# A change to a kernel

A Trainium2 kernel in raw Bass. Each change is traced through the code before it is run; then its result is given, and at the end why.

## The inputs

From the reference program:

~~~python
kernel_name = 'mk_adj_ffn_d1_adj_r2_0653f6'
~~~

The reference program's inputs, by name, type and shape:

~~~text
x: float32 [8, 1024, 128]
adj: float32 [8, 1024, 1024]
L0_gnn_w_se: float32 [3, 128]
L0_gnn_b_se: float32 [3]
L0_gnn_conv1_w: float32 [128, 128, 1]
L0_gnn_bn1_g: float32 [128]
L0_gnn_bn1_b: float32 [128]
L0_gnn_bn1_m: float32 [128]
L0_gnn_bn1_v: float32 [128]
L0_gnn_conv2_w: float32 [128, 128, 17]
L0_gnn_bn2_g: float32 [128]
L0_gnn_bn2_b: float32 [128]
L0_gnn_bn2_m: float32 [128]
L0_gnn_bn2_v: float32 [128]
L0_gnn_w_msg: float32 [128, 128]
L0_gnn_b_msg: float32 [128]
L0_gnn_w_ih: float32 [384, 256]
L0_gnn_b_ih: float32 [384]
L0_gnn_w_hh: float32 [384, 128]
L0_gnn_b_hh: float32 [384]
L0_ffn_attention_mask: float32 [8, 1, 1, 2048]
L0_ffn_wr: float32 [128, 1]
L0_ffn_br: float32 [1]
L0_ffn_w1: float32 [128, 512]
L0_ffn_b1: float32 [512]
L0_ffn_w2: float32 [512, 128]
L0_ffn_b2: float32 [128]
~~~

## The kernel

This version passes the check below. Parts that the changes do not touch are left out, as marked.

~~~python
from contextlib import ExitStack
import numpy as np
import concourse.bass as bass
from concourse import mybir
F32 = mybir.dt.float32
F32R = mybir.dt.float32r
BF16 = mybir.dt.bfloat16
U32, I32 = mybir.dt.uint32, mybir.dt.int32
ALU = mybir.AluOpType
ACT = mybir.ActivationFunctionType
P = 128
B = 8
N = 1024
T = N // P
D = 128
HALF = 512
NH = N // HALF
TH = HALF // P
K2 = 17
KO = K2 // 2
# ... lines 21 to 27 stand in the diff
S = 3
EPS = 1e-5
KEEP = N // 2 - 1
NE, NA = 2, 4
NX = 4
ROW = 2 * D + 2
R_W, R_AT = 2 * D, 2 * D + 1
# ... lines 35 to 43 stand in the diff
def constants():
    c = np.zeros((P, N_CONST), np.float32)
    c[:, C_ID:C_ID + P] = np.eye(P)
    c[:, C_TRI:C_TRI + P] = np.tril(np.ones((P, P)), -1)
# ... lines 48 to 61 left out
V_BIH, V_BHH, V_F1, V_F2, V_BR, V_BSE, V_MSG = 8, 11, 14, 18, 19, 20, 21
V_WR = V_MSG + D
N_LOADED = V_WR + D
# ... lines 65 to 70 stand in the diff
N_W = W_F2
def rows_of_embedding(a):
    r = np.zeros((P,) + a.shape[1:], a.dtype)
# ... lines 74 to 77 left out
def lay_out(i):
    g = {k.split("_", 1)[1]: np.asarray(v) for k, v in i.items() if k.startswith("L0_")}
    vecs = [g["gnn_bn1_g"], g["gnn_bn1_b"], g["gnn_bn1_m"], g["gnn_bn1_v"],
            g["gnn_bn2_g"], g["gnn_bn2_b"], g["gnn_bn2_m"], g["gnn_bn2_v"],
            *g["gnn_b_ih"].reshape(3, D), *g["gnn_b_hh"].reshape(3, D),
            *g["ffn_b1"].reshape(HT, D), g["ffn_b2"], np.repeat(g["ffn_br"], P),
            rows_of_embedding(g["gnn_b_se"])]
    vec = np.concatenate([np.stack(vecs, 1), np.tile(g["gnn_b_msg"], (P, 1)),
                          np.tile(g["ffn_wr"].T, (P, 1))], 1)
    ih = g["gnn_w_ih"].reshape(3, D, 2, D).transpose(3, 0, 2, 1).reshape(D, 6 * D)
    hh = g["gnn_w_hh"].reshape(3, D, D).transpose(2, 0, 1).reshape(D, 3 * D)
    f2 = g["ffn_w2"].reshape(HT, P, D).transpose(1, 0, 2).reshape(P, HT * D)
# ... lines 90 to 96 stand in the diff
    with ctx:
        def sb(name, shape, dt=F32):
            return ctx.enter_context(nc.sbuf_tensor(name, shape, dt))
        def bank(name):
            return ctx.enter_context(nc.psum_tensor(name, [P, HALF], F32))
        def sem(name):
            return ctx.enter_context(nc.semaphore(name))
        def f32(ap):
            return ap.bitcast(F32)
# ... lines 106 to 110 left out
        vec = sb("vec", [P, N_VEC])
        def col(k, n=1):
            return vec[:, k:k + n]
# ... lines 114 to 124 stand in the diff
        st = sb("st", [P, 2, T, 6])
        psum, pdif, pvar, nmean = (sb(n, [P, T]) for n in ("psum", "pdif", "pvar", "nmean"))
# ... lines 127 to 131 left out
        xT = sb("xT", [P, 2, N])
        xTH = sb("xTH", [P, 2, N], F32R)
# ... lines 134 to 149 stand in the diff
        gn = sb("gn", [P, NH, HALF])
        E = tr
# ... lines 152 to 158 stand in the diff
             [xflat[:, (HT + j) * HALF:(HT + j + 1) * HALF] for j in range(2)] + [xT[:, 0, half_] for half_ in
                                                                                  (slice(0, HALF), slice(HALF, N))]]
        Y = wk[:, :].rearrange("p (q n) -> p q n", q=2)
        O = xn[:, :, :].rearrange("p (q c) d -> p q c d", q=2)
        R = sb("R", [P, 2, T, ROW])
# ... lines 164 to 178 stand in the diff
        C0, C1 = bank("C0"), bank("C1")
        Db, Mb, Nb, Cb = (D0, D1), (M0, M1), (N0, N1), (C0, C1)
        w_in, c2_in, cst_in = sem("w_in"), sem("c2_in"), sem("cst_in")
# ... lines 182 to 186 left out
        prep_pool, prep_dve = sem("prep_pool"), sem("prep_dve")
        wH_ok, wL_ok = sem("wH_ok"), sem("wL_ok")
# ... lines 189 to 198 stand in the diff
        part1, part2 = sem("part1"), sem("part2")
        stats2, rstd2_ok = sem("stats2"), sem("rstd2_ok")
        c2_ps, xcH_ok, xcL_ok = sem("c2_ps"), sem("xcH_ok"), sem("xcL_ok")
        d_ps, exp_ok, k_ps, A_ok, nm_ps = (sem("d_ps"), sem("exp_ok"), sem("k_ps"), sem("A_ok"),
                                           sem("nm_ps"))
# ... lines 204 to 206 left out
        q1_ok, q2_ok, d_ok, e_ok, o_ok = (sem("q1_ok"), sem("q2_ok"), sem("d_ok"), sem("e_ok"),
                                          sem("o_ok"))
        back_ps, x1_ok = sem("back_ps"), sem("x1_ok")
# ... lines 210 to 217 left out
        f1_ps, g_ok, f2_in = sem("f1_ps"), sem("g_ok"), sem("f2_in")
# ... lines 219 to 224 left out
        def wait(eng, s, b, per, k):
            v = b * per + k
            if not isinstance(v, int) or v > 0:
                eng.wait_ge(s, v)
# ... lines 229 to 236 left out
        def half(h):
            return slice(h * HALF, (h + 1) * HALF)
# ... lines 239 to 241 left out
        out_rows = out.rearrange("b n d -> (b n) d")
# ... lines 243 to 256 stand in the diff
                if b > 1:
                    sp.wait_ge(x_in[b % 2], 16 * (b // 2))
                sp.dma_start(xall[:, b % NX, :, :], x_v[b]).then_inc(x_in[b % 2], 16)
            def load_adj(b):
                sp.wait_ge(k_ps, NU * b)
                sp.dma_start(adjb[:, :, :], adj_v[b]).then_inc(adj_in, 16)
            def load_adj0(t0, t1, pieces):
                if pieces:
                    sp.wait_ge(wL_ok, pieces)
                sp.dma_start(adjb[:, t0:t1, :], adj_v[0][:, t0:t1]).then_inc(adj0_in, 16)
# ... lines 267 to 271 left out
            def load_sel(b):
                sp.wait_ge(sel_out[b % 2], 16 * T * (b // 2 + 1))
                if b == 0:
                    sp.wait_ge(blank_out, 16 * B)
                if b >= NXS:
                    o_ = b - NXS
                    sp.wait_ge(out_done[o_ % 2], 16 * TH * (o_ // 2 + 1))
                sp.dma_start(Xs[:, b % NXS, :, :], sel[b].rearrange("(c p) r -> p c r", p=P)).then_inc(
                    sel_in[b % NXS], 16)
            for h, landed in ((0, x0_in), (1, x_in[0])):
                hs = slice(h * TH, (h + 1) * TH)
                sp.dma_start(xall[:, 0, hs, :], x_v[0][:, hs]).then_inc(landed, 16)
            sp.dma_start(cst[:, :], const).then_inc(cst_in, 16)
            sp.dma_start(vec[:, 0:N_LOADED], vectors).then_inc(vec_in, 16)
            sp.dma_start(raw_w[:, 0:W_IH], weights[:, 0:W_IH]).then_inc(w_in, 16)
            sp.dma_start(raw_c2, conv2_w).then_inc(c2_in, 16)
            sp.dma_start(wmsg[:, :], weights[:, W_MSG:W_MSG + D]).then_inc(wmsg_in, 16)
# ... lines 289 to 299 stand in the diff
            for b in range(B):
# ... lines 301 to 303 left out
                        load_x(b + NX - 1)
# ... lines 305 to 311 stand in the diff
                load_sel(b)
            for q in range(2):
                sp.wait_ge(base_out[q], 16 * (B // 2))
                sp.wait_ge(out_done[q], 16 * TH * (B // 2))
        @block.gpsimd
        def _(pool):
            nc.gpsimd.memset(col(V_EXP, T), -0.5).then_inc(prep_pool, 1)
# ... lines 319 to 322 left out
            def statistics(b, k, stats, part, done, rs, nm):
                s_, per = st[:, k, :, :], 5
# ... lines 325 to 349 left out
            def products(b, q):
                pool.wait_ge(xn2_ok, b + 1)
                wait(pool, rank_ok, b - 1, T, T)
                for h in range(NH):
                    ts = slice(h * TH, (h + 1) * TH)
                    nc.gpsimd.tensor_tensor(W[:, half(h)].rearrange("p (t d) -> p t d", t=TH), R[:, q, ts, 0:D],
                                            wr.unsqueeze(1).broadcast_to([P, TH, D]), ALU.mult).then_inc(prod_ok, 1)
            def inv_std2():
                pool.wait_ge(agg, 2)
                nc.gpsimd.tensor_tensor(rstd2[:, B - 1, :], ve[:, :], col(V_EXP, T), ALU.pow).then_inc(rstd2_ok, 1)
            inv_std(0)
# ... lines 361 to 366 stand in the diff
                pool.wait_ge(prep_pool, 2 + 2 * n)
                nc.gpsimd.tensor_tensor(col(tt), col(tt), col(V_EXP), ALU.pow).then_inc(prep_pool, 1)
# ... lines 369 to 388 left out
            def rows_home(b, p):
                pool.wait_ge(base_out[p], 16 * (b // 2 + 1))
                for c in range(TH):
                    pool.wait_ge(O_ok, TH * b + c + 1)
                    at = Xs[:, b % NXS, c, R_AT:R_AT + 1].bitcast(U32)
# ... lines 394 to 420 stand in the diff
                    products(b - 1, 1 - q)
# ... lines 422 to 441 left out
        def _(act):
            def relu_conv1(b):
                for h in range(NH):
                    at = slice(PH + h * HALF // 2, PH + (h + 1) * HALF // 2)
# ... lines 446 to 471 stand in the diff
                    wait(act, sH_ok, b, NH, h + 1)
                    nc.scalar.activation(U[:, hs], f32(sH[:, hs]), ACT.Identity, bias=mask(U_ONE),
                                         scale=mask(U_HI)).then_inc(UV0_ok, 1)
                    nc.scalar.activation(V[:, hs], f32(sH[:, hs]), ACT.Identity, bias=mask(V_ONE),
                                         scale=mask(V_HI)).then_inc(UV0_ok, 1)
            def relu_msg(b):
                for h in range(NH):
                    wait(act, mb_ok, b, NH, h + 1)
# ... lines 480 to 497 stand in the diff
                    if t % TH == TH - 1:
                        i.then_inc(xn_ok, 1)
            def normalise2(b, q, ts):
                if ts[0] == 0:
                    wait(act, rstd2_ok, b, 1, 1)
                    wait(act, x1_ok, b, NH, NH)
# ... lines 504 to 506 left out
                for t in ts:
                    i = nc.scalar.activation(R[:, q, t, 0:D], xall[:, b % NX, t, :], ACT.Identity,
                                             bias=nmr2[:, b, t:t + 1], scale=rstd2[:, b, t:t + 1])
                if ts[-1] == T - 1:
                    i.then_inc(xn2_ok, 1)
# ... lines 512 to 517 stand in the diff
                    if b > 0 and u in N2_AT:
# ... lines 519 to 538 left out
            def gates(b, h):
# ... lines 540 to 542 left out
                nc.scalar.activation(ga[:, h, :], nh[:, :], ACT.Identity, bias=col(V_NHB),
                                     scale=0.5).then_inc(ga_ok, 1)
# ... lines 545 to 548 left out
            def candidate(b, h):
                wait(act, q2_ok, b, NH, h + 1)
                wait(act, back_ps, b - 1, NH, NH)
                nc.scalar.activation(gn[:, h, :], ga[:, h, :], ACT.Tanh, bias=col(V_BIH + 2)).then_inc(gn_ok, 1)
            nc.scalar.preload_act_table(ACT.Exp)
            act.wait_ge(w_in, 16)
            def hi_of_weights(n):
                raw, dst = PIECES[n]
# ... lines 557 to 578 stand in the diff
                exps(b)
# ... lines 580 to 589 left out
            def gelu(b, p, j):
# ... lines 591 to 593 left out
                nc.scalar.activation(g[p][j], up_banks[(HT * b + j) % LU][:, :], ACT.Gelu_apprx_tanh,
                                     bias=col(V_F1 + j)).then_inc(g_ok, 1)
# ... lines 596 to 624 left out
        def _(dve):
            TS, TT, STT = nc.vector.tensor_scalar, nc.vector.tensor_tensor, nc.vector.scalar_tensor_tensor
# ... lines 627 to 664 left out
            def parameters():
# ... lines 666 to 674 left out
                small(TS(col(V_GB, 2), col(V_GB, 2), 0.5, None, ALU.mult), False)
                small(TS(col(V_NHB), col(V_BHH + 2), 0.5, None, ALU.mult), False)
                assert n_dve == N_PARAM
            def lo_of_weights(n):
                raw, dst = PIECES[n]
                dve.wait_ge(wH_ok, n + 1)
# ... lines 681 to 690 stand in the diff
                    wait(dve, xT_ok, b, NH, h + 1)
# ... lines 692 to 707 stand in the diff
                STT(ga[:, h, :], tr[:, h, :], 1.0, ga[:, h, :], ALU.add, ALU.mult).then_inc(q1_ok, 1)
                wait(dve, q1_ok, b, NH, h + 1)
                wait(dve, gate_ps, b, 8, 4 * h + 4)
                TT(ga[:, h, :], ga[:, h, :], ni[:, :], ALU.add).then_inc(q2_ok, 1)
            def blend(b, h):
                wait(dve, d_ok, b, NH, h + 1)
                wait(dve, tz_ok, b, NH, h + 1)
                STT(ga[:, h, :], tz[:, h, :], 1.0, ga[:, h, :], ALU.add, ALU.mult).then_inc(e_ok, 1)
                wait(dve, e_ok, b, NH, h + 1)
                STT(gn[:, h, :], ga[:, h, :], 0.5, gn[:, h, :], ALU.mult, ALU.add).then_inc(o_ok, 1)
            def add_msg_bias(b):
                for h in range(NH):
                    wait(dve, m_ps, b, NH, h + 1)
                    if h == 0:
# ... lines 722 to 733 stand in the diff
                    wait(dve, UV0_ok, b, 2 * NH, 2 * h + 2)
                    STT(U[:, hs], f32(sL[:, hs]), mask(U_LO), f32(U[:, hs]), ALU.mult, ALU.add).then_inc(UV_ok, 1)
                    STT(V[:, hs], f32(sL[:, hs]), mask(V_LO), f32(V[:, hs]), ALU.mult, ALU.add).then_inc(UV_ok, 1)
            def state_to_nodes(b, bank_):
                for h in range(NH):
                    wait(dve, back_ps, b, NH, h + 1)
                    xs = xall[:, b % NX, h * TH:(h + 1) * TH, :]
                    TT(xs, xs, bank_[h][:, :].rearrange("p (t d) -> p t d", t=TH), ALU.add).then_inc(x1_ok, 1)
            def conv_sum(b, k):
                wait(dve, c2_ps, b, 2, k + 1)
                wait(dve, pre_ok, b, 2, k + 1)
                hs = half(k)
# ... lines 746 to 759 stand in the diff
                    wait(dve, nmH_ok, b, NH, h + 1)
                    TT(nmL[:, half(h)], Nb[h][:, :], f32(nmH[:, half(h)]), ALU.subtract).then_inc(nmL_ok, 1)
            def node_weights(b, q):
                wait(dve, prod_ok, b, NH, NH)
                nc.vector.tensor_reduce(wv[:, :], W[:, :].rearrange("p (t d) -> p t d", t=T), mybir.AxisListType.X,
                                        ALU.add).then_inc(dot_ok, 1)
                wait(dve, dot_ok, b, 1, 1)
# ... lines 767 to 773 stand in the diff
                    wait(dve, ridx_ok, b - 1, NH, NH)
                else:
                    TS(junk[:, k, 0:t * P], W[:, 0:t * P], w, None, ALU.is_ge, ALU.add,
                       accum_out=acc[:, 0, t:t + 1])
                TS(junk[:, k, t * P:N], W[:, t * P:], w, None, ALU.is_gt, ALU.add, accum_out=acc[:, 1, t:t + 1])
                i = STT(junk[:, k, N:], W[:, t * P:(t + 1) * P], w, tril, ALU.is_equal, ALU.mult,
                        accum_out=acc[:, 2, t:t + 1])
                i.then_inc(rank_ok, 1)
            def indices(b, q, h):
# ... lines 783 to 788 left out
                TT(ridx[:, q, ts], acc[:, 0, ts], acc[:, 1, ts], ALU.add).then_inc(ridx_ok, 1)
# ... lines 790 to 793 left out
            lo_of_weights(0)
# ... lines 795 to 823 stand in the diff
                    indices(b - 2, q, 1)
                conv_sum(b, 0)
                for u in range(NU):
# ... lines 827 to 935 left out
        def _(pe):
            MM, TR = nc.tensor.matmul, nc.tensor.transpose
            def three(out_, wgt, hi, lo, start, stop):
                MM(out_, wgt(0), hi, start=start, stop=False)
                MM(out_, wgt(0), lo, start=False, stop=False)
                return MM(out_, wgt(1), hi, start=False, stop=stop)
# ... lines 942 to 947 left out
            def conv1(b, q):
                wait(pe, q2_ok, b - 1, NH, 1)
                for h in range(NH):
                    wait(pe, xTL_ok, b, NH, h + 1)
                    three(Db[h][:, :], weight(W_C1), xTH[:, q, half(h)], xTL[:, q, half(h)],
                          True, True).then_inc(c1_ps, 1)
            def embedding(b, q):
                wait(pe, tz_ok, b - 1, NH, 1)
                for h in range(NH):
                    three(Mb[h][:, :], weight(W_SE), xTH[:, q, half(h)], xTL[:, q, half(h)],
                          True, True).then_inc(s_ps, 1)
            def messages(b, q):
                if b == 0:
# ... lines 961 to 996 stand in the diff
                    wait(pe, o_ok, b, NH, NH)
                    for k in range(TH):
                        i = TR(bank_[h][:, k * P:(k + 1) * P], gn[:, h, k * P:(k + 1) * P], ident)
                    i.then_inc(back_ps, 1)
            def row_of_weights(b, q, h, bank_):
# ... lines 1002 to 1006 left out
            def front(b, u):
                t, h = divmod(u, NH)
                if u == 0:
                    wait(pe, UV_ok, b, 2 * NH, 2 * NH)
                    if b == 0:
                        pe.wait_ge(adj0_in, 48)
                    else:
                        wait(pe, adj_in, b, 16, 0)
                    wait(pe, msg_ok, b, NH, NH)
                    wait(pe, s_ok, b, 2 * NH, 2 * NH)
# ... lines 1017 to 1029 stand in the diff
                    if b > 0 and u == row_at(b) + 1:
                        wait(pe, y2_ok, b, 2, 2)
                        for h in range(NH):
                            row_of_weights(b - 1, 1 - q, h, Cb[h])
                    if u == NU + 1 and not last:
                        wait(pe, exp_ok, b, NU, NU)
# ... lines 1036 to 1048 stand in the diff
                def wh(gate):
                    return weight(W_HH + gate * D)
                if isinstance(b, int) and b == 0:
                    pe.wait_ge(wL_ok, len(PIECES))
                if h == 0:
                    wait(pe, A_ok, b, NU, NU)
# ... lines 1055 to 1062 left out
            def gru_rest(b, h, q, parts, last):
                r, z, ni, nh, X, XC, NM, wi, wh = parts
# ... lines 1065 to 1074 left out
                three(r[:, :], wi(0, 1), *NM, False, True).then_inc(gate_ps, 1)
                three(z[:, :], wi(1, 1), *NM, False, True).then_inc(gate_ps, 1)
                three(ni[:, :], wi(2, 1), *NM, False, True).then_inc(gate_ps, 1)
            pe.wait_ge(cst_in, 16)
            nodes_to_features(0)
            pe.wait_ge(wL_ok, 1)
            def step(b, q, first, last):
                conv1(b, q)
# ... lines 1083 to 1092 stand in the diff
                    gru_rest(b, h, q, gru(b, h, q), last)
            over_batches(pe, step)
            def sel_to_features(b):
                pe.wait_ge(sel_in[b % NXS], 16 * (b // NXS + 1))
                if b == 0:
                    pe.wait_ge(q2_ok, NH * (B - 1) + 1)
# ... lines 1099 to 1170 left out
def kernel(**inputs):
# ... lines 1172 to 1175 left out
    vectors, weights, conv2_w = lay_out(inputs)
# ... lines 1177 to 1186 left out
~~~

## The check

Each version is built for the chip and then run in the instruction-level simulator with its race detector on. The run must end, and the outputs must be finite and agree with the reference within bounds. A version can fail by a data race, a semaphore race, a deadlock, NaN or inf, wrong values, a read of memory that it has not written, or a refusal by the build. The simulator fills memory that was never written with NaN and refuses most reads of bytes that still belong to an earlier tile.

## Change 1, to the kernel above

~~~diff
--- before.py
+++ after.py
@@ -21,7 +21,11 @@
 KE = KO + 1
 PAD = K2 // 2
 PH = PAD // 2
-LP = HALF + PAD
+LP = HALF + PAD + 2
+LZ = HALF + PAD + 1
+Q = HALF // 2
+LQ = Q + PH
+KQ = KO // 2
 HID = 4 * D
 HT = HID // D
 NU = T * NH
@@ -35,9 +39,8 @@
 NXS = 7
 LAG = 3
 W_AT, W_LAST = 11, 10
-SPLIT = 1
 N2_AT = (1, 2, 3, 5)
-EARLY = {3: 0, 5: 1, 7: 2}
+EARLY = {3: 0, 7: 1, 11: 2}
 C_ID, C_TRI, C_MASK = 0, P, 2 * P
 U_HI, U_LO, U_ONE, V_HI, V_LO, V_ONE = range(6)
 N_CONST = 2 * P + 6
@@ -65,6 +68,11 @@
 V_SC1, V_SC2, V_SH1, V_SH2, V_T1, V_T2, V_GB, V_NHB, V_EXP = (
     N_LOADED + k for k in (0, 1, 2, 3, 4, 5, 6, 8, 9))
 N_VEC = V_EXP + T
+T_S, T_SC, T_WEC, T_WOC = 0, KO, KO + KQ, KO + 2 * KQ
+T_WE = KO + 3 * KQ
+T_WO = T_WE + KE
+N_TAP = T_WO + KO
+N_SUM = T_WE
 W_C1, W_SE, W_MSG, W_IH = 0, D, 2 * D, 3 * D
 W_HH, W_F1 = W_IH + 6 * D, W_IH + 9 * D
 W_F2 = W_F1 + HID
@@ -90,7 +98,8 @@
     wall = np.concatenate([g["gnn_conv1_w"][:, :, 0].T, rows_of_embedding(g["gnn_w_se"]).T,
                            g["gnn_w_msg"].T, ih, hh, g["ffn_w1"], f2], 1)
     taps = g["gnn_conv2_w"].transpose(1, 2, 0)
-    conv2 = np.concatenate([taps[:, 0::2], taps[:, 1::2]], 1).reshape(D, K2 * D)
+    conv2 = np.concatenate([taps[:, 0:K2 - 1:4], taps[:, 2:K2 - 1:4], taps[:, K2 - 1:],
+                            taps[:, 1::4], taps[:, 3::4]], 1).reshape(D, K2 * D)
     return vec, wall, conv2
 def build(nc, x, adj, vectors, weights, conv2_w, const, out):
     ctx = ExitStack()
@@ -114,11 +123,10 @@
         bmsg = col(V_MSG, D)
         wr = col(V_WR, D)
         wall = sb("wall", [P, 2, N_W], F32R)
-        wc2 = sb("wc2", [P, 2, (KO + K2) * D], F32R)
+        wc2 = sb("wc2", [P, 2, N_TAP * D], F32R)
         def weight(at):
             return lambda k: wall[:, k, at:at + D]
         xall = sb("xall", [P, NX, T, D])
-        wf2 = sb("wf2", [P, HT, D])
         wmsg = sb("wmsg", [P, D])
         adjb = sb("adjb", [P, T, N])
         xn = sb("xn", [P, T, D])
@@ -134,16 +142,14 @@
         xTL = sb("xTL", [P, 2, N], F32R)
         wk = sb("wk", [P, N])
         hab = sb("hab", [P, 2, LP])
-        bH = sb("bH", [P, LP], F32R)
-        bL = sb("bL", [P, LP], F32R)
-        ef = sb("ef", [P, 4, LP], F32R)
-        sH = sb("sH", [P, N], F32R)
-        sL = sb("sL", [P, N], F32R)
+        zR = sb("zR", [P, 2, 2, 3, LQ], F32R)
         U = sb("U", [P, N], F32R)
         V = sb("V", [P, N], F32R)
-        xc = ef[:, :, PH:PH + HALF]
-        nmH, nmL = sH, sL
+        zflat = zR[:, :, :, :, :].rearrange("p k z r m -> p k (z r m)")
+        xc = zflat[:, :, 6 * LQ - N:]
+        nmH, nmL = V, U
         msgF = sb("msgF", [P, T, D])
+        wf2 = msgF[:, 0:HT, :]
         tr = sb("tr", [P, NH, HALF])
         tz = sb("tz", [P, NH, HALF])
         ga = sb("ga", [P, NH, HALF])
@@ -152,7 +158,7 @@
         A = [tz[:, 0, :], tz[:, 1, :], ga[:, 0, :], ga[:, 1, :]]
         flat = adjb[:, :, :].rearrange("p t n -> p (t n)")
         raw_w, raw_c2 = flat[:, 0:N_W], flat[:, N_W:N_W + K2 * D]
-        raw_s = flat[:, N_W + K2 * D:N_W + (K2 + KO) * D]
+        raw_s = flat[:, N_W + K2 * D:N_W + (K2 + N_SUM) * D]
         Xs = flat[:, 0:NXS * TH * ROW].rearrange("p (s c r) -> p s c r", s=NXS, c=TH)
         xflat = xall[:, :, :, :].rearrange("p s t d -> p (s t d)")
         g = [[xflat[:, j * HALF:(j + 1) * HALF] for j in range(HT)],
@@ -164,15 +170,21 @@
         W = sb("W", [P, N])
         junk = sb("junk", [P, 2, N + P], BF16)
         efF = junk[:, :, :].rearrange("p k n -> p (k n)").bitcast(F32)
-        eF, fF = efF[:, 0:HALF], efF[:, HALF:N + 1]
+        eF, fF = efF[:, 0:LZ], efF[:, LP:LP + LZ]
+        scratch = tr[:, :, :].rearrange("p h n -> p (h n)")
+        EF1 = scratch[:, 0:2 * LQ]
+        EF3 = EF1
+        EF2 = xn[:, :, :].rearrange("p t d -> p (t d)")[:, 0:2 * LQ]
+        C1S = scratch[:, N - Q:N]
         G1 = tz[:, 0, :]
+        GS = (tz[:, 1, :], ga[:, 1, :])
         acc = sb("acc", [P, 3, T])
         wv = sb("wv", [P, T])
         blank = sb("blank", [1, ROW])
         ridx = sb("ridx", [P, 2, T], U32)
         sel = [nc.dram_tensor(f"sel{b}", (HALF, ROW), F32).ap() for b in range(B)]
         N_PARAM = 10
-        T0_TAPS, T0_FREE = N_W // N, -(-(N_W + (K2 + KO) * D) // N)
+        T0_TAPS, T0_FREE = N_W // N, -(-(N_W + (K2 + N_SUM) * D) // N)
         D0, D1 = bank("D0"), bank("D1")
         M0, M1 = bank("M0"), bank("M1")
         N0, N1 = bank("N0"), bank("N1")
@@ -189,10 +201,10 @@
         stats1, rstd_ok, xn_ok = sem("stats1"), sem("rstd_ok"), sem("xn_ok")
         mom1, mom2, agg = sem("mom1"), sem("mom2"), sem("agg")
         xT_ps, xT_ok, xTH_ok, xTL_ok = sem("xT_ps"), sem("xT_ok"), sem("xTH_ok"), sem("xTL_ok")
-        sum_w = sem("sum_w")
-        c1_ps, ab_ok, bH_ok, bL_ok = sem("c1_ps"), sem("ab_ok"), sem("bH_ok"), sem("bL_ok")
-        ef_ok, efH_ok, efL_ok = sem("ef_ok"), sem("efH_ok"), sem("efL_ok")
-        g1_ps, g1_ok, pre_ok, y2_ok = sem("g1_ps"), sem("g1_ok"), sem("pre_ok"), sem("y2_ok")
+        sum_w, pair_w = sem("sum_w"), sem("pair_w")
+        c1_ps, ab_ok, z_ok, zH_ok, zL_ok = sem("c1_ps"), sem("ab_ok"), sem("z_ok"), sem("zH_ok"), sem("zL_ok")
+        p1_ps, c1s_ok, g1_ok, gs_ok = sem("p1_ps"), sem("c1s_ok"), sem("g1_ok"), sem("gs_ok")
+        cc_ps, pre_ok, y2_ok = sem("cc_ps"), sem("pre_ok"), sem("y2_ok")
         s_ps, s_ok, sH_ok, sL_ok = sem("s_ps"), sem("s_ok"), sem("sH_ok"), sem("sL_ok")
         UV0_ok, UV_ok = sem("UV0_ok"), sem("UV_ok")
         m_ps, mb_ok, msg_ok = sem("m_ps"), sem("mb_ok"), sem("msg_ok")
@@ -243,14 +255,33 @@
         def scattered(q, b):
             wait_sel, wait_base = 16 * T * (b // 2), 16 * (b // 2)
             return (sel_out[q], wait_sel), (base_out[q], wait_base)
-        PIECES = [(raw_w[:, 0:W_IH], wall[:, :, 0:W_IH]), (raw_c2, wc2[:, :, KO * D:]),
-                  (raw_s, wc2[:, :, 0:KO * D]), (raw_w[:, W_IH:], wall[:, :, W_IH:])]
+        def taps(at, n):
+            return slice(at * D, (at + n) * D)
+        PIECES = [(raw_w[:, 0:W_IH], wall[:, :, 0:W_IH]),
+                  (raw_s[:, taps(T_S, T_WEC)], wc2[:, :, taps(T_S, T_WEC)]),
+                  (raw_s[:, taps(T_WEC, 2 * KQ)], wc2[:, :, taps(T_WEC, 2 * KQ)]),
+                  (raw_c2, wc2[:, :, taps(T_WE, K2)]), (raw_w[:, W_IH:], wall[:, :, W_IH:])]
+        TAPS_IN = 4
+        RAW_E, RAW_LAST, RAW_O = raw_c2[:, taps(0, KO)], raw_c2[:, taps(KO, 1)], raw_c2[:, taps(KE, KO)]
+        ZB, ZEF1, ZE, ZEF2, ZF, ZEF3 = range(1, 7)
+        NZ = 6
+        EF1_AT, E_AT, F_AT, EF2_AT, EF3_AT = range(1, 6)
+        def phase(ap, s, n=LQ):
+            return ap[:, s:s + 2 * n - 1:2]
+        def odd_row(z):
+            return zR[:, :, z, 0, :]
+        def diff_rows(z):
+            return zflat[:, :, (3 * z + 1) * LQ:(3 * z + 3) * LQ]
         def parity(ap, k):
             return ap.rearrange("p (m two) -> p two m", two=2)[:, k, :]
         def xc_parity(k, p):
-            return ef[:, k:k + 2, PH:PH + HALF].rearrange("p h (m two) -> p h two m", two=2)[:, :, p, :]
-        def in_halves(ap):
-            return ap.rearrange("p (h m) -> p h m", h=NH)
+            return xc[:, k, :].rearrange("p (r s two) -> p two s r", s=2, two=2)[:, p, :, :]
+        def x_parity(ap, p):
+            return ap.rearrange("p (r s two) -> p two s r", s=2, two=2)[:, p, :, :]
+        def phases(ap):
+            return ap.rearrange("p (s r) -> p s r", s=2)
+        def on_phases(ap):
+            return ap.unsqueeze(1).broadcast_to([P, 2, Q])
         @block.sync
         def _(sp):
             def load_x(b):
@@ -289,11 +320,10 @@
             load_x(1)
             sp.dma_start(raw_w[:, W_IH:], weights[:, W_IH:N_W]).then_inc(w2_in, 16)
             load_adj0(T0_FREE, T, 0)
-            load_adj0(T0_TAPS, T0_FREE, 3)
-            load_adj0(0, T0_TAPS, 4)
+            load_adj0(T0_TAPS, T0_FREE, TAPS_IN)
+            load_adj0(0, T0_TAPS, TAPS_IN + 1)
             for b in range(2, NX):
                 load_x(b)
-            sp.dma_start(wf2[:, :, :], weights[:, N_W:].rearrange("p (j d) -> p j d", d=D)).then_inc(f2_in, 16)
             sp.wait_ge(blank_ok, 2)
             for b in range(B):
                 sp.dma_start(sel[b][HALF - 1:HALF, :], blank[:, :]).then_inc(blank_out, 16)
@@ -305,7 +335,10 @@
                 if b < B - 1:
                     load_adj(b + 1)
             sp.wait_ge(k_ps, NU * B)
-            for b in range(NXS):
+            load_sel(0)
+            sp.wait_ge(nm_ps, NU * B)
+            sp.dma_start(wf2[:, :, :], weights[:, N_W:].rearrange("p (j d) -> p j d", d=D)).then_inc(f2_in, 16)
+            for b in range(1, NXS):
                 load_sel(b)
             store_base(B - 1)
             for b in range(NXS, B):
@@ -361,6 +394,11 @@
             nc.gpsimd.memset(blank[:, 0:R_AT], 0.0).then_inc(blank_ok, 1)
             nc.gpsimd.iota(blank[:, R_AT:R_AT + 1].bitcast(I32), [[1, 1]], base=B * N,
                            channel_multiplier=0).then_inc(blank_ok, 1)
+            pool.wait_ge(c2_in, 16)
+            nc.gpsimd.tensor_tensor(raw_s[:, taps(T_WEC, KQ)], RAW_E[:, 0:KQ * D], RAW_E[:, KQ * D:],
+                                    ALU.add).then_inc(pair_w, 1)
+            nc.gpsimd.tensor_tensor(raw_s[:, taps(T_WOC, KQ)], RAW_O[:, 0:KQ * D], RAW_O[:, KQ * D:],
+                                    ALU.add).then_inc(pair_w, 1)
             pool.wait_ge(vec_in, 16)
             for n, (vv, tt) in enumerate(((V_V1, V_T1), (V_V2, V_T2))):
                 nc.gpsimd.tensor_scalar(col(tt), col(vv), EPS, None, ALU.add).then_inc(prep_pool, 1)
@@ -394,27 +432,44 @@
                     nc.gpsimd.indirect_dma_start(
                         out_rows, bass.IndirectOffsetOnAxis(ap=at, axis=0), O[:, p, c, :], None,
                         bounds_check=B * N - 1, oob_is_err=False).then_inc(out_done[p], 16)
+            def phase_differences(ef, z):
+                nc.gpsimd.tensor_tensor(ef[:, 0:LQ], phase(z, 0), phase(z, 1), ALU.subtract)
+                nc.gpsimd.tensor_tensor(ef[:, LQ:2 * LQ], phase(z, 2), phase(z, 1), ALU.subtract).then_inc(z_ok, 1)
+            def differences_of_b(b):
+                wait(pool, ab_ok, b, NH, NH)
+                wait(pool, q1_ok, b - 1, NH, NH)
+                phase_differences(EF1, hab[:, 1, :])
             def differences(b):
-                wait(pool, ab_ok, b, NH, NH)
                 if b > 1:
                     pool.wait_ge(rank_ok, T * (b - 2) + T - 3)
                 a, bb = hab[:, 0, :], hab[:, 1, :]
-                nc.gpsimd.tensor_tensor(eF, a[:, PH:PH + HALF], bb[:, PH:PH + HALF],
-                                        ALU.subtract).then_inc(ef_ok, 1)
-                nc.gpsimd.tensor_tensor(fF, a[:, PH:PH + HALF + 1], bb[:, PH - 1:PH + HALF],
-                                        ALU.subtract).then_inc(ef_ok, 1)
-            def residual(b, q):
-                wait(pool, g1_ok, b, 1, 1)
-                wait(pool, sL_ok, b, NH, NH)
-                for k in range(2):
-                    nc.gpsimd.tensor_tensor(wk[:, half(k)], G1, parity(xT[:, q, :], k), ALU.add).then_inc(pre_ok, 1)
+                nc.gpsimd.tensor_tensor(eF, a[:, 0:LZ], bb[:, 0:LZ], ALU.subtract).then_inc(z_ok, 1)
+                nc.gpsimd.tensor_tensor(fF, a[:, 1:LZ + 1], bb[:, 0:LZ], ALU.subtract).then_inc(z_ok, 1)
+            def differences_of_e(b):
+                wait(pool, z_ok, b, 5, E_AT)
+                wait(pool, xT_ps, b, NH, NH)
+                phase_differences(EF2, eF)
+            def differences_of_f(b):
+                wait(pool, z_ok, b, 5, F_AT)
+                wait(pool, zL_ok, b, NZ, ZEF1)
+                phase_differences(EF3, fF)
+            def residual(b, q, k):
+                if k == 0:
+                    wait(pool, sL_ok, b, NH, NH)
+                wait(pool, gs_ok, b, 2, k + 1)
+                nc.gpsimd.tensor_tensor(phases(wk[:, half(k)]), phases(GS[k]), x_parity(xT[:, q, :], k),
+                                        ALU.add).then_inc(pre_ok, 1)
             def step(b, q, first, last):
+                differences_of_b(b)
                 differences(b)
                 if not first:
                     state_less_candidate(b - 1, 1, 1 - q)
+                differences_of_e(b)
+                differences_of_f(b)
+                residual(b, q, 0)
                 if not last:
                     statistics1(b + 1)
-                residual(b, q)
+                residual(b, q, 1)
                 if not first:
                     statistics2(b - 1)
                     row_numbers(b - 1, 1 - q)
@@ -446,26 +501,31 @@
                     wait(act, c1_ps, b, NH, h + 1)
                     nc.scalar.activation(hab[:, :, at], Db[h][:, :].rearrange("p (m two) -> p two m", two=2),
                                          ACT.Relu, bias=col(V_SH1), scale=col(V_SC1)).then_inc(ab_ok, 1)
-                    nc.scalar.activation(bH[:, at], parity(Db[h][:, :], 1), ACT.Relu, bias=col(V_SH1),
-                                         scale=col(V_SC1)).then_inc(bH_ok, 1)
-            def hi_of_differences(b):
-                wait(act, ef_ok, b, 2, 1)
-                nc.scalar.activation(ef[:, 0, PH:PH + HALF], eF, ACT.Copy).then_inc(efH_ok, 1)
-                wait(act, ef_ok, b, 2, 2)
-                nc.scalar.activation(ef[:, 1, PH - 1:PH + HALF], fF, ACT.Copy).then_inc(efH_ok, 1)
-            def embed(b):
-                for h in range(NH):
-                    wait(act, s_ps, b, NH, h + 1)
-                    if h == 0:
-                        wait(act, xcL_ok, b - 1, 2, 2)
-                    nc.scalar.activation(wk[0:64, half(h)], Mb[h][0:64, :], ACT.Identity,
-                                         bias=vec[0:64, V_BSE:V_BSE + 1]).then_inc(s_ok, 1)
-                    nc.scalar.activation(wk[64:P, half(h)], Mb[h][64:P, :], ACT.Square,
-                                         bias=vec[64:P, V_BSE:V_BSE + 1]).then_inc(s_ok, 1)
+            def hi_of_odd(b, z, src, ready, n, per):
+                wait(act, ready, b, per, n)
+                if src is fF:
+                    wait(act, p1_ps, b, 2, 1)
+                nc.scalar.activation(odd_row(z)[:, 0, :], phase(src, 1), ACT.Copy).then_inc(zH_ok, 1)
+            def hi_of_pair(b, z, src, n):
+                wait(act, z_ok, b, 5, n)
+                if n == EF3_AT:
+                    wait(act, p1_ps, b, 2, 2)
+                nc.scalar.activation(diff_rows(z)[:, 0, :], src, ACT.Copy).then_inc(zH_ok, 1)
+            def embed(b, q, h):
+                wait(act, s_ps, b, NH, h + 1)
+                if h == 0:
+                    wait(act, xcL_ok, b - 1, 2, 2)
+                nc.scalar.activation(wk[0:64, half(h)], Mb[h][0:64, :], ACT.Identity,
+                                     bias=vec[0:64, V_BSE:V_BSE + 1]).then_inc(s_ok, 1)
+                nc.scalar.activation(wk[64:P, half(h)], Mb[h][64:P, :], ACT.Square,
+                                     bias=vec[64:P, V_BSE:V_BSE + 1]).then_inc(s_ok, 1)
+            def embed_hi(b, q):
+                sH = xTH[:, 1 - q, :]
                 for h in range(NH):
                     wait(act, s_ok, b, 2 * NH, 2 * h + 2)
                     nc.scalar.activation(sH[:, half(h)], wk[:, half(h)], ACT.Copy).then_inc(sH_ok, 1)
-            def distance_hi(b):
+            def distance_hi(b, q):
+                sH = xTH[:, 1 - q, :]
                 wait(act, d_ps, b - 1, NU, NU)
                 for h in range(NH):
                     hs = half(h)
@@ -480,18 +540,19 @@
                     m = msgF[:, h * TH:(h + 1) * TH, :]
                     nc.scalar.activation(m, m, ACT.Relu).then_inc(msg_ok, 1)
             def common_part(b):
-                wait(act, g1_ps, b, 1, 1)
-                wait(act, e_ok, b - 1, NH, 1)
-                nc.scalar.activation(G1, C0[:, :], ACT.Identity, bias=col(V_SH2), scale=col(V_SC2)).then_inc(g1_ok, 1)
+                wait(act, p1_ps, b, 2, 1)
+                nc.scalar.activation(C1S, N0[:, 0:Q], ACT.Identity, bias=col(V_SH2),
+                                     scale=col(V_SC2)).then_inc(c1s_ok, 1)
             def conv_hi(b, k):
                 wait(act, y2_ok, b, 2, k + 1)
                 wait(act, c2_ps, b, 2, 2)
-                nc.scalar.activation(xc_parity(0, k), in_halves(wk[:, half(k)]), ACT.Relu).then_inc(xcH_ok, 1)
+                nc.scalar.activation(xc_parity(0, k), phases(wk[:, half(k)]), ACT.Relu).then_inc(xcH_ok, 1)
             def row_of_weights(b, h, bank_):
                 wait(act, wt_ps, b, NH, h + 1)
                 nc.scalar.activation(W[:, half(h)], bank_[:, :], ACT.Copy).then_inc(W_ok, 1)
             def normalise(b):
                 wait(act, rstd_ok, b, 1, 1)
+                wait(act, zL_ok, b - 1, NZ, ZEF2)
                 for t in range(T):
                     i = nc.scalar.activation(xn[:, t, :], xall[:, b % NX, t, :], ACT.Identity,
                                              bias=nmr[:, t:t + 1], scale=rstd[:, t:t + 1])
@@ -512,6 +573,8 @@
             def exps(b):
                 for u in range(NU):
                     wait(act, d_ps, b, NU, u + 1)
+                    if u == 0:
+                        wait(act, zL_ok, b, NZ, ZEF3)
                     wait(act, A_ok, b, NU, u + 1 - NE)
                     nc.scalar.activation(E[:, u % NE, :], Db[u % NH][:, :], ACT.Exp,
                                          scale=-1.0).then_inc(exp_ok, 1)
@@ -557,22 +620,30 @@
                 nc.scalar.activation(dst[:, 0], raw, ACT.Copy).then_inc(wH_ok, 1)
             hi_of_weights(0)
             copy_xT(0, 0)
-            act.wait_ge(c2_in, 16)
+            act.wait_ge(sum_w, 2)
             hi_of_weights(1)
-            act.wait_ge(sum_w, 1)
+            act.wait_ge(pair_w, 2)
             hi_of_weights(2)
+            hi_of_weights(3)
             act.wait_ge(prep_dve, N_PARAM)
             def step(b, q, first, last):
                 relu_conv1(b)
+                hi_of_odd(b, 0, hab[:, 1, :], ab_ok, NH, NH)
                 if not first:
                     candidate(b - 1, 1)
-                hi_of_differences(b)
+                hi_of_pair(b, 0, EF1, EF1_AT)
+                embed(b, q, 0)
+                hi_of_odd(b, 1, eF, z_ok, E_AT, 5)
+                embed(b, q, 1)
+                common_part(b)
+                embed_hi(b, q)
+                hi_of_pair(b, 1, EF2, EF2_AT)
+                hi_of_odd(b, 0, fF, z_ok, F_AT, 5)
+                hi_of_pair(b, 0, EF3, EF3_AT)
                 if first:
                     act.wait_ge(w2_in, 16)
-                    hi_of_weights(3)
-                embed(b)
-                common_part(b)
-                distance_hi(b)
+                    hi_of_weights(4)
+                distance_hi(b, q)
                 relu_msg(b)
                 if not last:
                     normalise(b + 1)
@@ -681,10 +752,7 @@
                 TT(dst[:, 1], raw, f32(dst[:, 0]), ALU.subtract).then_inc(wL_ok, 1)
             def zero_pads():
                 nc.vector.memset(acc[:, 0, 0:1], 0.0)
-                for hb in (f32(bH[:, :]), f32(bL[:, :]), hab[:, 0, :], hab[:, 1, :],
-                           *(f32(ef[:, k, :]) for k in range(4))):
-                    nc.vector.memset(hb[:, 0:PH], 0.0)
-                    i = nc.vector.memset(hb[:, PH + HALF:], 0.0)
+                i = nc.vector.memset(hab[:, :, :], 0.0)
                 small(i, False)
             def lo_of_xT(b, q):
                 for h in range(NH):
@@ -692,16 +760,21 @@
                     wait(dve, xTH_ok, b, NH, h + 1)
                     TT(xTL[:, q, half(h)], xT[:, q, half(h)], f32(xTH[:, q, half(h)]),
                        ALU.subtract).then_inc(xTL_ok, 1)
-            def lo_of_b(b):
-                wait(dve, ab_ok, b, NH, NH)
-                wait(dve, bH_ok, b, NH, NH)
-                at = slice(PH, PH + HALF)
-                TT(bL[:, at], hab[:, 1, at], f32(bH[:, at]), ALU.subtract).then_inc(bL_ok, 1)
-            def lo_of_differences(b):
-                wait(dve, efH_ok, b, 2, 1)
-                TT(ef[:, 2, PH:PH + HALF], eF, f32(ef[:, 0, PH:PH + HALF]), ALU.subtract).then_inc(efL_ok, 1)
-                wait(dve, efH_ok, b, 2, 2)
-                TT(ef[:, 3, PH - 1:PH + HALF], fF, f32(ef[:, 1, PH - 1:PH + HALF]), ALU.subtract).then_inc(efL_ok, 1)
+            def lo_of_odd(b, z, src, n):
+                wait(dve, zH_ok, b, NZ, n)
+                TT(odd_row(z)[:, 1, :], phase(src, 1), f32(odd_row(z)[:, 0, :]), ALU.subtract).then_inc(zL_ok, 1)
+            def lo_of_pair(b, z, src, n):
+                wait(dve, zH_ok, b, NZ, n)
+                TT(diff_rows(z)[:, 1, :], src, f32(diff_rows(z)[:, 0, :]), ALU.subtract).then_inc(zL_ok, 1)
+            def common_of_b(b):
+                wait(dve, p1_ps, b, 2, 2)
+                wait(dve, c1s_ok, b, 1, 1)
+                STT(phases(G1), phases(C0[:, :]), col(V_SC2), on_phases(C1S), ALU.mult, ALU.add).then_inc(g1_ok, 1)
+            def common_added(b, k):
+                wait(dve, cc_ps, b, 2, k + 1)
+                wait(dve, g1_ok, b, 1, 1)
+                cc = (N0[:, Q:2 * Q], N1[:, 0:Q])[k]
+                STT(phases(GS[k]), on_phases(cc), col(V_SC2), phases(G1), ALU.mult, ALU.add).then_inc(gs_ok, 1)
             def new_gate(b, h):
                 ni = D0 if h == 0 else N0
                 wait(dve, tr_ok, b, NH, h + 1)
@@ -722,12 +795,14 @@
                         wait(dve, nm_ps, b - 1, NU, NU)
                     TT(msgF[:, h * TH:(h + 1) * TH, :], Db[h][:, :].rearrange("p (t d) -> p t d", t=TH),
                        bmsg.unsqueeze(1).broadcast_to([P, TH, D]), ALU.add).then_inc(mb_ok, 1)
-            def distance_lo(b):
+            def distance_lo(b, q):
+                sH, sL = xTH[:, 1 - q, :], xTL[:, 1 - q, :]
                 for h in range(NH):
                     hs = half(h)
                     wait(dve, sH_ok, b, NH, h + 1)
                     TT(sL[:, hs], wk[:, hs], f32(sH[:, hs]), ALU.subtract).then_inc(sL_ok, 1)
-            def distance_operands(b):
+            def distance_operands(b, q):
+                sL = xTL[:, 1 - q, :]
                 for h in range(NH):
                     hs = half(h)
                     wait(dve, sL_ok, b, NH, h + 1)
@@ -746,14 +821,14 @@
                 STT(wk[:, hs], (C1, C0)[k][:, :], col(V_SC2), wk[:, hs], ALU.mult, ALU.add).then_inc(y2_ok, 1)
             def conv_lo(b, k):
                 wait(dve, xcH_ok, b, 2, k + 1)
-                STT(xc_parity(2, k), in_halves(wk[:, half(k)]), 0.0, f32(xc_parity(0, k)), ALU.max,
+                STT(xc_parity(1, k), phases(wk[:, half(k)]), 0.0, f32(xc_parity(0, k)), ALU.max,
                     ALU.subtract).then_inc(xcL_ok, 1)
             def weigh(b, u):
                 wait(dve, exp_ok, b, NU, u + 1)
                 wait(dve, k_ps, b, NU, u + 1)
                 wait(dve, nm_ps, b, NU, u + 1 - NA)
-                if u == 0:
-                    wait(dve, pre_ok, b, 2, 2)
+                if u in (1, 3):
+                    wait(dve, pre_ok, b, 2, (u + 1) // 2)
                 TT(A[u % NA], E[:, u % NE, :], Mb[u % NH][:, :], ALU.mult).then_inc(A_ok, 1)
             def lo_of_nmp(b):
                 for h in range(NH):
@@ -767,7 +842,7 @@
                 TS(R[:, q, :, R_W], wv[:, :], col(V_BR), None, ALU.add).then_inc(w_ok, 1)
             def rank(b, q, t):
                 w, k = R[:, q, t, R_W:R_W + 1], t % 2
-                dve.wait_ge(efL_ok, 2 * min(B, b + 2 + (t > 4 and b < B - 2)))
+                dve.wait_ge(zL_ok, NZ * min(B, b + 2 + (t > 4 and b < B - 2)))
                 wait(dve, rank_ok, b, T, t - 1)
                 if t == 0:
                     wait(dve, W_ok, b, NH, NH)
@@ -795,29 +870,41 @@
             lo_of_xT(0, 0)
             parameters()
             dve.wait_ge(c2_in, 16)
-            TT(raw_s, raw_c2[:, 0:KO * D], raw_c2[:, KE * D:], ALU.add).then_inc(sum_w, 1)
+            sums = raw_s[:, taps(T_S, KO)]
+            TT(sums, RAW_E, RAW_O, ALU.add).then_inc(sum_w, 1)
+            dve.wait_ge(sum_w, 1)
+            TT(raw_s[:, taps(T_SC, KQ)], sums[:, 0:KQ * D], sums[:, KQ * D:], ALU.add).then_inc(sum_w, 1)
             lo_of_weights(1)
             lo_of_weights(2)
+            lo_of_weights(3)
             def step(b, q, first, last):
                 if not first:
                     new_gate(b - 1, 1)
-                lo_of_b(b)
+                lo_of_odd(b, 0, hab[:, 1, :], ZB)
+                lo_of_pair(b, 0, EF1, ZEF1)
+                add_msg_bias(b)
+                lo_of_odd(b, 1, eF, ZE)
+                if not first:
+                    blend(b - 1, 1)
+                lo_of_pair(b, 1, EF2, ZEF2)
+                common_of_b(b)
+                lo_of_odd(b, 0, fF, ZF)
+                lo_of_pair(b, 0, EF3, ZEF3)
+                distance_lo(b, q)
+                common_added(b, 0)
+                if first:
+                    lo_of_weights(4)
+                else:
+                    state_to_nodes(b - 1, Mb)
+                distance_operands(b, q)
                 if not last:
                     dve.wait_ge(x_in[1 - q], (b + q) * 8 + 16)
                     moments1(b + 1)
-                add_msg_bias(b)
-                if first:
-                    lo_of_weights(3)
-                else:
-                    blend(b - 1, 1)
-                lo_of_differences(b)
-                distance_lo(b)
                 if not first:
-                    state_to_nodes(b - 1, Nb)
                     if last:
                         rank(b - 2, q, 5)
                     moments2(b - 1)
-                distance_operands(b)
+                common_added(b, 1)
                 if last:
                     rank(b - 2, q, 6)
                     rank(b - 2, q, 7)
@@ -961,36 +1048,49 @@
                     pe.wait_ge(wmsg_in, 16)
                 for h in range(NH):
                     wait(pe, ab_ok, b, NH, h + 1)
-                    wait(pe, bH_ok, b, NH, h + 1)
                     for k in range(TH):
                         o_ = Db[h][:, k * P:(k + 1) * P]
                         i = MM(o_, xT[:, q, tile(h, k)], wmsg[:, :], start=True, stop=True)
                     i.then_inc(m_ps, 1)
-            def conv_taps(bank_, at, hi, lo, ks, start, stop):
-                for k in ks:
-                    cols = slice(k, k + HALF)
-                    w = at if k < KO else KO
-                    i = three(bank_, lambda v: wc2[:, v, (w + k) * D:(w + k + 1) * D], hi[:, cols], lo[:, cols],
-                              start and k == ks[0], stop and k == ks[-1])
+            def conv_taps(out_, ws, z, row):
+                for k, w in enumerate(ws):
+                    cols = slice(k, k + Q)
+                    i = three(out_, lambda v: wc2[:, v, w * D:(w + 1) * D], zR[:, 0, z, row, cols],
+                              zR[:, 1, z, row, cols], k == 0, k == len(ws) - 1)
                 return i
             def conv_common(b):
                 if b == 0:
-                    pe.wait_ge(wL_ok, 3)
-                wait(pe, bL_ok, b, 1, 1)
+                    pe.wait_ge(wL_ok, 2)
+                wait(pe, zL_ok, b, NZ, ZB)
+                wait(pe, q2_ok, b - 1, NH, 2)
                 wait(pe, tz_ok, b - 1, NH, 2)
-                conv_taps(C0[:, :], 0, bH, bL, range(KE), True, True).then_inc(g1_ps, 1)
-            def conv_even(b, ks):
-                wait(pe, efL_ok, b, 2, 1)
-                i = conv_taps(C1[:, :], KO, ef[:, 0, :], ef[:, 2, :], ks, ks[0] == 0, ks[-1] == KO)
-                if ks[-1] == KO:
-                    i.then_inc(c2_ps, 1)
+                sums = range(T_SC, T_SC + KQ)
+                conv_taps(N0[:, 0:Q], (*sums, T_WE + KO), 0, 0).then_inc(p1_ps, 1)
+                wait(pe, zL_ok, b, NZ, ZEF1)
+                conv_taps(C0[:, 0:Q], (*range(T_S, T_S + KQ), T_WE + KO), 0, 1)
+                conv_taps(C0[:, Q:2 * Q], range(T_S + KQ, T_S + KO), 0, 2).then_inc(p1_ps, 1)
+            def conv_even_common(b):
+                wait(pe, zL_ok, b, NZ, ZE)
+                conv_taps(N0[:, Q:2 * Q], (*range(T_WEC, T_WEC + KQ), T_WE + KO), 1, 0).then_inc(cc_ps, 1)
+            def conv_even(b):
+                wait(pe, zL_ok, b, NZ, ZEF2)
+                conv_taps(C1[:, 0:Q], (*range(T_WE, T_WE + KQ), T_WE + KO), 1, 1)
+                conv_taps(C1[:, Q:2 * Q], range(T_WE + KQ, T_WE + KO), 1, 2).then_inc(c2_ps, 1)
             def conv_odd(b):
-                wait(pe, g1_ok, b, 1, 1)
-                wait(pe, efL_ok, b, 2, 2)
-                for k in range(KO):
-                    if k in EARLY:
-                        front(b, EARLY[k])
-                    i = conv_taps(C0[:, :], KO + KE, ef[:, 1, :], ef[:, 3, :], (k,), k == 0, k == KO - 1)
+                wait(pe, zL_ok, b, NZ, ZF)
+                n = 0
+                for out_, at, row in ((N1[:, 0:Q], T_WOC, 0), (C0[:, 0:Q], T_WO, 1), (C0[:, Q:2 * Q], T_WO + KQ, 2)):
+                    if row == 1:
+                        i.then_inc(cc_ps, 1)
+                        wait(pe, g1_ok, b, 1, 1)
+                        wait(pe, zL_ok, b, NZ, ZEF3)
+                    for k in range(KQ):
+                        if n in EARLY:
+                            front(b, EARLY[n])
+                        n += 1
+                        cols = slice(k, k + Q)
+                        i = three(out_, lambda v: wc2[:, v, (at + k) * D:(at + k + 1) * D], zR[:, 0, 0, row, cols],
+                                  zR[:, 1, 0, row, cols], k == 0, k == KQ - 1)
                 i.then_inc(c2_ps, 1)
             def state_back(b, bank_):
                 for h in range(NH):
@@ -1017,13 +1117,14 @@
                 if u >= NH:
                     wait(pe, exp_ok, b, NU, u + 1 - NH)
                 MM(Db[h][:, :], U[:, t * P:(t + 1) * P], V[:, half(h)], start=True, stop=True).then_inc(d_ps, 1)
+                if u == 0:
+                    wait(pe, x1_ok, b - 1, NH, NH)
                 if u >= NH:
                     wait(pe, A_ok, b, NU, u + 1 - NH)
                 for k in range(TH):
                     i = TR(Mb[h][:, k * P:(k + 1) * P], adjb[:, h * TH + k, t * P:(t + 1) * P], ident)
                 i.then_inc(k_ps, 1)
             def adjacency(b, q, last):
-                wait(pe, x1_ok, b - 1, NH, NH)
                 for u in range(LAG, NU + LAG):
                     if u < NU:
                         front(b, u)
@@ -1036,13 +1137,15 @@
                         nodes_to_features(b + 1)
                     v = u - LAG
                     t, h = divmod(v, NH)
+                    if t == 0:
+                        wait(pe, gs_ok, b, 2, h + 1)
                     wait(pe, A_ok, b, NU, v + 1)
                     MM(Nb[h][:, :], msgF[:, t, :], A[v % NA], start=t == 0, stop=t == T - 1).then_inc(nm_ps, 1)
             def gru(b, h, q):
                 r, z, ni, nh = (M0, M1, D0, D1) if h == 0 else (C0, C1, N0, N1)
                 hs = half(h)
                 X = (xTH[:, q, hs], xTL[:, q, hs])
-                XC = (xc[:, h, :], xc[:, 2 + h, :])
+                XC = (xc[:, 0, hs], xc[:, 1, hs])
                 NM = (nmH[:, hs], nmL[:, hs])
                 def wi(gate, part):
                     return weight(W_IH + (2 * gate + part) * D)
@@ -1083,10 +1186,11 @@
                 embedding(b, q)
                 messages(b, q)
                 conv_common(b)
-                conv_even(b, range(0, SPLIT))
+                conv_even_common(b)
                 if not first:
-                    state_back(b - 1, Nb)
-                conv_even(b, range(SPLIT, KE))
+                    wait(pe, s_ok, b, 2 * NH, 2 * NH)
+                    state_back(b - 1, Mb)
+                conv_even(b)
                 conv_odd(b)
                 adjacency(b, q, last)
                 for h in range(NH):
~~~

### Trace

**Step 1. The diff in order.**
- Constants: LP=522, LZ=521, Q=256, LQ=260, KQ=4; SPLIT goes; EARLY is {3:0, 7:1, 11:2}.
- Tap indices T_S..N_TAP; host tap order split by phase.
- Buffers: wc2 grows; wf2 moves into msgF; bH, bL, ef, sH, sL go; zR arrives; xc aliases zR; nmH/nmL alias V/U.
- raw_s grows. eF/fF lie in junk, EF1/EF3/C1S in tr, EF2 in xn, G1/GS in tz and ga.
- Semaphores pair_w, z_ok, zH_ok, zL_ok, p1_ps, c1s_ok, gs_ok, cc_ps replace older ones; PIECES has five entries.
- sync: adj0 waits 4 and 5; wf2 loads late.
- gpsimd: weight sums, phase differences, residual split.
- scalar: hi pieces, embed split, common_part on N0, extra waits.
- vector: lo pieces, common_of_b, common_added, new step order.
- tensor: conv_common in N0/C0, conv_even_common in N0, conv_even in C1, conv_odd in N1/C0, state_back in Mb, waits moved.

**Step 2. Shapes.** `phase(ap, s)` with s=2 takes 2:521:2, the indices 2..520, 260 of them. eF has 521 elements, so it fits. fF is efF[522:1043], and junk holds 2·1152 bf16 = 1152 fp32. EF1 is 520 of tr's 1024; C1S is 768..1023, disjoint. xc begins at 6·260−1024 = 536. Every read is within its buffer.

**Step 3. Never-written bytes.** hab gets one memset over all 522 columns, then relu_conv1 fills 4..515. Pads are therefore zero. zR's rows are wholly written (260 columns) by hi and lo copies. Nothing unwritten is read here.

**Step 4. Weights.** Is `pe.wait_ge(wL_ok, 2)` too small, since conv_common also uses tap T_WE+KO, which is piece 3? The same function then waits zL_ok ZB = 1 at b=0. vector runs `lo_of_weights(3)` before step 0's first lo_of_odd, and that waits wH_ok 4. The later wait covers it. raw staging ends at 2048+37·128 = 6784, giving T0_TAPS=2 and T0_FREE=7; three adj0 loads make 48, as front waits.

**Step 5. Counting.** gpsimd increments z_ok in the order EF1, E, F, EF2, EF3, which matches EF1_AT..EF3_AT = 1..5. scalar's order is ZB, ZEF1, ZE, ZEF2, ZF, ZEF3, matching 1..6, and vector follows the same order. For b=1, ZE means 9; for b=7, 45.

**Step 6. Aliases in tr, xn, junk.** EF1 over tr: `wait(pool, q1_ok, b - 1, NH, NH)` follows the last read of tr by new_gate. EF3 over EF1: gpsimd waits zL_ok ZEF1. exps over EF3: `wait(act, zL_ok, b, NZ, ZEF3)`. EF2 over xn: xT_ps before, and normalise(b+1) waits zL_ok 6b+4 after. junk: gpsimd at b=2 waits rank_ok 5, and rank(0, t≥5) waits zL_ok 18, so eF and fF are consumed first. These hold.

**Step 7. zR reuse.** F over B in z=0 row 0: `if src is fF: wait(act, p1_ps, b, 2, 1)`. EF3 over EF1: p1_ps 2. xc over zR: conv_hi waits c2_ps 2. The next batch's EF1 copy over xc columns 536..779 waits z_ok, reached through q1_ok of the previous batch's second gate half; part of gru_rest is left out, so that read order is not fully shown.

**Step 8. Deadlock.** Middle trip b=3. tensor needs ZB and ZEF1; ZEF1 needs EF1 from gpsimd, which needs q1_ok from new_gate at the head of vector's step. scalar's candidate needs q2_ok, also from there. common_part needs p1_ps 1, which needs ZB only. gpsimd's residual 0 needs gs_ok 1, from common_added(b, 0) before moments1; statistics1 follows, and common_added(b, 1) comes after moments1. No cycle appears. At b=7 the missing statistics1 removes waits only.

**Step 9. Banks M and C.** state_back into Mb first waits s_ok for both halves. front's `if u == 0: wait(pe, x1_ok, b - 1, NH, NH)` stands before the transposes into Mb. C0: common_of_b reads it after p1_ps 2, and conv_odd waits g1_ok before writing C0 again. C1 is read after c2_ps 1. Both banks are guarded.

**Step 10. Bank N0.** Two accumulators share it. tensor writes `conv_taps(N0[:, 0:Q], ...).then_inc(p1_ps, 1)`. scalar reads that half: `wait(act, p1_ps, b, 2, 1)`, then `nc.scalar.activation(C1S, N0[:, 0:Q], ...)`. tensor, after the C0 taps, writes the other half: `wait(pe, zL_ok, b, NZ, ZE)`, then `conv_taps(N0[:, Q:2 * Q], ...)`.

Is scalar's read ordered before that write? scalar's queue runs hi_of_odd for E (zH_ok 3), then `embed(b, q, 1)`, then `common_part(b)`. vector's lo_of_odd for E needs zH_ok 3 only, and gives zL_ok 3. So zL_ok 3 may be reached while scalar is still in embed or has just begun common_part. The intervening tensor waits, ZEF1 among them, concern still earlier scalar work. c1s_ok is awaited only by vector's common_of_b, which comes after ZEF2, later than ZE. No tensor wait before the N0[:, Q:] matmuls rests on c1s_ok.

At b=0: p1_ps=1 lets scalar read; zL_ok=3 lets tensor write. Neither side waits for the other. The columns are disjoint (0..255 against 256..511), yet 512 fp32 make one 2 KiB bank. The Trainium skill's PSUM page says a TensorE write and a ScalarE access to one bank and quadrant collide even at disjoint columns, and that guarding must be by bank and quadrant. Both touch all 128 partitions.

**Step 11. The other N0/N1 accesses.** common_added(b, 0) reads N0[:, Q:] after cc_ps 1, and adjacency writes N0 only after gs_ok 1. N1 is read after cc_ps 2 and rewritten after gs_ok 2. conv_common waits q2_ok 2 and tz_ok 2 for the old gate banks. Only the pair in step 10 is open.

**Step 12. Weighing.** Semaphore counts, aliases and waits elsewhere trace clean on the printed lines. The open pair on bank N0 recurs in every batch, and no line orders it. Values could still come out right, but an ordering check by bank should report a conflict between the tensor write of N0[:, 256:512] and the scalar read of N0[:, 0:256]. The forecast is a data race on a PSUM bank, met first in batch 0; the remaining doubt is whether timing or the detector's granularity lets it through.

Verdict before the run: it fails with a data race (chance of passing: 17 in 100).

### Result

The version failed with a data race.

~~~text
PsumBankConflict: PSUM bank conflict (core 0): PE WRITE(N0) and the earlier Activation READ(N0) both use PSUM bank 4, partitions 0-31, and nothing orders them: the earlier instruction is Activation instruction #18 and engine PE is only synchronized with Activation instructions through #15.
Prior Instruction I-1068 : ACT Activation wait:S[p1_ps]>=1 out=[dt.float32@tr_set+768:[[1024, 128], [1, 256]]] in=[dt.float32@N0_set:[[512, 128], [1, 256]], dt.float32@vec_set+280:[[294, 128], [1, 1]], dt.float32@vec_set+278:[[294, 128], [1, 1]], 0] func=ActivationFunctionType.Identity  update:S[c1s_ok]++1
Current Instruction I-4346 :  PE Matmult wait:S[zL_ok]>=3 out=[dt.float32@N0_set+256:[[512, 128], [1, 256]]] in=[dt.float32r@zR_set+780:[[3120, 128], [1, 256]], dt.float32r@wc2_set+1536:[[9472, 128], [1, 128]]] start_tensor_calc=True stop_tensor_calc=False tile_size=(128, 128) tile_position=(0, 0) 
~~~

## Trying a fix

Step 10 found this fault: Activation #18 is the `C1S` read of N0[:, 0:256] after p1_ps >= 1, and PE's zL_ok >= 3 orders it only through Activation #15. A repair has to make PE await c1s_ok before the first matmul into N0[:, 256:512]; the wait belongs in `conv_even_common`.

~~~diff
--- before.py
+++ after.py
@@ -1071,4 +1071,5 @@
                 conv_taps(C0[:, Q:2 * Q], range(T_S + KQ, T_S + KO), 0, 2).then_inc(p1_ps, 1)
             def conv_even_common(b):
+                wait(pe, c1s_ok, b, 1, 1)
                 wait(pe, zL_ok, b, NZ, ZE)
                 conv_taps(N0[:, Q:2 * Q], (*range(T_WEC, T_WEC + KQ), T_WE + KO), 1, 0).then_inc(cc_ps, 1)
~~~

c1s_ok is incremented once a batch by the very read in the message, so the count b + 1 closes the pair in every batch. A cycle is unlikely: common_part needs p1_ps 1, which PE has already given, and the embed before it needs s_ps from PE's earlier embedding. The next c1s_ok increment follows the next p1_ps, behind this wait. Left-out code and aliases that the first fault hid remain the main doubt. Chance of passing: 82 in 100.

The patched version failed with a data race.

~~~text
RaceCondition: Single-core race (core 0)
WRITE(tz) without proper synchronization with prior op READ(tz) which is DVE instruction #68, but this WRITE is only synchronized with DVE instructions through #67.
Prior Instruction I-2463 : DVE TensorScalarPtr wait:S[g1_ok]>=1 out=[dt.float32@ga_set+512:[[1024, 128], [1, 512]]] in=[dt.float32@N1_set:[[512, 128], [0, 2], [1, 256]], dt.float32@vec_set+278:[[294, 128], [1, 1]], dt.float32@tz_set:[[1024, 128], [1, 512]]] op0=AluOpType.mult reverse0=False op1=AluOpType.add reverse1=False apply_transpose=False is_tensor_scalar_addr=False is_scalar_tensor_tensor=True is_tensor_tensor_scan=False negate_second_output=False  update:S[gs_ok]++1
[cut]
~~~

### A second try, on top of the first

The PsumBankConflict is gone and a fault that it hid now shows. DVE #68, which waits g1_ok >= 1, reads `G1` (tz[:, 0, :]) and N1 and writes `GS[1]`: it is `common_added(b, 1)` of batch 0. The message is cut before the writer. The recount points to `weigh(b, 0)`, whose `A[0]` is tz[:, 0, :]. moments1 stands just before `common_added(b, 1)`; likely its sums reach `weigh` through rstd_ok, normalise and exp_ok, which gives "through #67". The pre_ok 1 in `conv_sum(b, 0)` covers only gs_ok 1. The change replaced `if u == 0: wait(dve, pre_ok, b, 2, 2)` by waits at u = 1 and 3, which guard `GS[0]` and `GS[1]` but not `G1`. Before u = 0, gs_ok must be awaited through 2. Waiting on gs_ok keeps residual's later waits as the change set them.

~~~diff
--- before.py
+++ after.py
@@ -828,4 +828,6 @@
                 wait(dve, k_ps, b, NU, u + 1)
                 wait(dve, nm_ps, b, NU, u + 1 - NA)
+                if u == 0:
+                    wait(dve, gs_ok, b, 2, 2)
                 if u in (1, 3):
                     wait(dve, pre_ok, b, 2, (u + 1) // 2)
~~~

gs_ok rises twice a batch, so the count 2b + 2 is reached when the second `common_added` has completed, and the write of `A[0]` then follows the last read of `G1`. Both increments come from instructions earlier in vector's own queue, so no new cycle arises, and the next increment lies behind the wait. Other printed reuses of tz and ga carry waits such as e_ok, back_ps, pre_ok or nm_ps. A further hidden fault in left-out lines is the main doubt. Chance of passing: 80 in 100.

The patched version passed the check.

The run confirms that the two waits together satisfy the check; it was not run on a chip. The second message went once `gs_ok` 2 was awaited, which bears out `weigh` as the writer, though the path that the try calls likely rests on left-out lines of moments1 and statistics. The first wait cures the bank conflict. The second meets the check's demand: both instructions stand in vector's strict FIFO queue, and nothing shown here tells whether a chip would need that wait. It gives up the overlap of tensor's second N0 group with scalar's read and keeps the rest of the change.

## Why change 1 failed

The Trainium skill's PSUM page gives the rule that decides the first fault: two engines must be kept apart by bank and quadrant, even at disjoint columns, and 512 fp32 fill one 2 KiB bank.

On a chip (not run), an overlap would raise `PSUM_COLLISION` and can corrupt the read; whether the two overlap depends on timing. Before change 1 `common_part` read `C0`, and `conv_odd` waited for `g1_ok` before rewriting that bank.

The second fault falls under another rule: the check wants a wait or an explicit drain between a read and a later overwrite of the same bytes even when both are in vector's queue. Before change 1 gpsimd's `residual` was what read `G1`, and `pre_ok` 2 at u = 0 reported both of those reads complete.

The trace in hindsight. Step 10 decided the first fault: it named the exact pair and applied the rule by bank. The first message settles step 12's doubt about "the detector's granularity": the check works by bank.

Step 12 is wrong that "Semaphore counts, aliases and waits elsewhere trace clean". Step 6 traced only tr, xn and junk. `G1` shares tz[:, 0, :] with `A[0]`, and the run of the first try failed there; the patched version waits for `gs_ok` 2 at that point.

One slip, in step 8: "common_part needs p1_ps 1, which needs ZB only". Before that increment `conv_common` also waits for `q2_ok` 2 and `tz_ok` 2 of batch b-1, so at b=3 for batch 2. The deadlock finding does not turn on it.

Step 7 rests partly on left-out lines of `gru_rest`, as it says.

To carry over. When a change packs two accumulators into one PSUM bank and quadrant, check that every access by another engine to one half is ordered, before or after, against each tensor write to the other half, since disjoint columns give no protection. When it moves or splits a wait, list every buffer that the old wait protected, and find for each the last read and the wait that now covers it.
